# Second y1 buffer for the drain steps, with the y1 store semaphore split by step parity

A Trainium2 kernel in raw Bass, reviewed for correctness before it was run.

## The reference

~~~python
import numpy as np
import jax
import jax.numpy as jnp
def _softmax(x, axis=-1):
    return jax.nn.softmax(x, axis=axis)
def _gelu(x):
    return jax.nn.gelu(x, approximate=True)
def _silu(x):
    return jax.nn.silu(x)
def _sigmoid(x):
    return jax.nn.sigmoid(x)
def _layernorm(x, axis=-1, eps=1e-5):
    m = jnp.mean(x, axis=axis, keepdims=True)
    v = jnp.var(x, axis=axis, keepdims=True)
    return (x - m) / jnp.sqrt(v + eps)
def _scatter_add(tgt, idx, src, axis=0):
    return tgt.at[idx].add(src)
def _segment_sum(src, seg, n):
    return jax.ops.segment_sum(src, seg, n)
kernel_name = 'mk_conv_seq_d2_conv_nchw256_8c8d96'
def setup_inputs(seed: int = 0):
    np.random.seed(seed)
    _w = jnp.asarray
    def _rec_inputs():
        import jax
        import jax.numpy as jnp
        _gk = jax.random.key(seed)
        x = -0.0002928 + 1 * jax.random.normal(jax.random.fold_in(_gk, 1), (4, 256, 64, 64), jnp.float32)
        return x
    x = _rec_inputs()
    def _L0_conv_setup():
        import jax, jax.numpy as jnp
        import numpy as np
        from jax import lax
        B, C, H, W = (4, 256, 64, 64)
        DN = ('NCHW', 'OIHW', 'NCHW')
        key = jax.random.key(seed)
        k1, k2, k3, k4, k5 = jax.random.split(key, 5)
        x = jax.random.normal(k1, (B, C, H, W), dtype=jnp.float32)
        w1 = jax.random.normal(k2, (128, C, 7, 7), dtype=jnp.float32) * 0.02
        b1 = jax.random.normal(k3, (128,), dtype=jnp.float32) * 0.02
        w2 = jax.random.normal(k4, (49, 128, 1, 1), dtype=jnp.float32) * 0.02
        b2 = jax.random.normal(k5, (49,), dtype=jnp.float32) * 0.02
        return {'x': x, 'w1': w1, 'b1': b1, 'w2': w2, 'b2': b2}
    _L0_conv_all = _L0_conv_setup()
    _L0_conv_in = {k: v for k, v in _L0_conv_all.items() if k in ('w1', 'b1', 'w2', 'b2', )}
    del _L0_conv_all
    def _L1_conv_setup():
        import jax, jax.numpy as jnp
        import numpy as np
        EPS = 1e-05
        def _conv(x, w, stride=1, pad=0):
            return jax.lax.conv_general_dilated(x, w, window_strides=(stride, stride), padding=[(pad, pad), (pad, pad)], dimension_numbers=('NCHW', 'OIHW', 'NCHW'))
        def _bn_train(x, gamma, beta):
            mean = x.mean(axis=(0, 2, 3), keepdims=True)
            var = x.var(axis=(0, 2, 3), keepdims=True)
            xn = (x - mean) * jax.lax.rsqrt(var + EPS)
            return gamma[None, :, None, None] * xn + beta[None, :, None, None]
        key = jax.random.key(seed)
        ks = jax.random.split(key, 4)
        N, Cin, H, W = (32, 256, 56, 56)
        mid = 64
        return {'x': jax.random.normal(ks[0], (N, Cin, H, W), jnp.float32), 'w1': jax.random.normal(ks[1], (mid, Cin, 1, 1), jnp.float32), 'g1': jnp.ones((mid,), jnp.float32), 'b1': jnp.zeros((mid,), jnp.float32), 'w2': jax.random.normal(ks[2], (mid, mid, 3, 3), jnp.float32), 'g2': jnp.ones((mid,), jnp.float32), 'b2': jnp.zeros((mid,), jnp.float32), 'w3': jax.random.normal(ks[3], (4 * mid, mid, 1, 1), jnp.float32), 'g3': jnp.ones((4 * mid,), jnp.float32), 'b3': jnp.zeros((4 * mid,), jnp.float32)}
    _L1_conv_all = _L1_conv_setup()
    _L1_conv_in = {k: v for k, v in _L1_conv_all.items() if k in ('w1', 'g1', 'b1', 'w2', 'g2', 'b2', 'w3', 'g3', 'b3', )}
    del _L1_conv_all
    return {
        "x": x,
        "L0_conv_w1": _L0_conv_in["w1"],
        "L0_conv_b1": _L0_conv_in["b1"],
        "L0_conv_w2": _L0_conv_in["w2"],
        "L0_conv_b2": _L0_conv_in["b2"],
        "L1_conv_w1": _L1_conv_in["w1"],
        "L1_conv_g1": _L1_conv_in["g1"],
        "L1_conv_b1": _L1_conv_in["b1"],
        "L1_conv_w2": _L1_conv_in["w2"],
        "L1_conv_g2": _L1_conv_in["g2"],
        "L1_conv_b2": _L1_conv_in["b2"],
        "L1_conv_w3": _L1_conv_in["w3"],
        "L1_conv_g3": _L1_conv_in["g3"],
        "L1_conv_b3": _L1_conv_in["b3"],
    }
def reference(x, L0_conv_w1, L0_conv_b1, L0_conv_w2, L0_conv_b2, L1_conv_w1, L1_conv_g1, L1_conv_b1, L1_conv_w2, L1_conv_g2, L1_conv_b2, L1_conv_w3, L1_conv_g3, L1_conv_b3):
    import jax
    import jax.numpy as jnp
    def _L0_conv_ref(x, w1, b1, w2, b2):
        import jax, jax.numpy as jnp
        import numpy as np
        from jax import lax
        B, C, H, W = (4, 256, 64, 64)
        DN = ('NCHW', 'OIHW', 'NCHW')
        k = lax.conv_general_dilated(x, w1, window_strides=(1, 1), padding=[(6, 6), (6, 6)], rhs_dilation=(2, 2), dimension_numbers=DN) + b1[None, :, None, None]
        k = lax.conv_general_dilated(k, w2, window_strides=(1, 1), padding=[(0, 0), (0, 0)], dimension_numbers=DN) + b2[None, :, None, None]
        attn = jax.nn.softmax(k, axis=1)
        xp = jnp.pad(x, ((0, 0), (0, 0), (6, 6), (6, 6)))
        shifts = jnp.stack([xp[:, :, 2 * u:2 * u + x.shape[2], 2 * v:2 * v + x.shape[3]] for u in range(7) for v in range(7)], axis=1)
        return jnp.einsum('bkchw,bkhw->bchw', shifts, attn)
    def _L1_conv_ref(x, w1, g1, b1, w2, g2, b2, w3, g3, b3):
        import jax, jax.numpy as jnp
        import numpy as np
        EPS = 1e-05
        def _conv(x, w, stride=1, pad=0):
            return jax.lax.conv_general_dilated(x, w, window_strides=(stride, stride), padding=[(pad, pad), (pad, pad)], dimension_numbers=('NCHW', 'OIHW', 'NCHW'))
        def _bn_train(x, gamma, beta):
            mean = x.mean(axis=(0, 2, 3), keepdims=True)
            var = x.var(axis=(0, 2, 3), keepdims=True)
            xn = (x - mean) * jax.lax.rsqrt(var + EPS)
            return gamma[None, :, None, None] * xn + beta[None, :, None, None]
        residual = x
        h = jax.nn.relu(_bn_train(_conv(x, w1, 1, 0), g1, b1))
        h = jax.nn.relu(_bn_train(_conv(h, w2, 1, 1), g2, b2))
        h = _bn_train(_conv(h, w3, 1, 0), g3, b3)
        return jax.nn.relu(h + residual)
    def _gn(v, G=32, eps=1e-5):
        B_, C_, H_, W_ = v.shape
        g = v.reshape(B_, G, C_ // G, H_, W_)
        m = jnp.mean(g, axis=(2, 3, 4), keepdims=True)
        s = jnp.var(g, axis=(2, 3, 4), keepdims=True)
        return ((g - m) / jnp.sqrt(s + eps)).reshape(v.shape)
    def _ln_c(v, eps=1e-6):
        m = jnp.mean(v, axis=1, keepdims=True)
        s = jnp.var(v, axis=1, keepdims=True)
        return (v - m) / jnp.sqrt(s + eps)
    def _ln_t(v, eps=1e-5):
        m = jnp.mean(v, axis=-1, keepdims=True)
        s = jnp.var(v, axis=-1, keepdims=True)
        return (v - m) / jnp.sqrt(s + eps)
    def _to_tokens(v):
        B_, C_, H_, W_ = v.shape
        return v.reshape(B_, C_, H_ * W_).transpose(0, 2, 1)
    def _from_tokens(t, like):
        B_, C_, H_, W_ = like.shape
        return t.transpose(0, 2, 1).reshape(B_, C_, H_, W_)
    x = _L0_conv_ref(x, L0_conv_w1, L0_conv_b1, L0_conv_w2, L0_conv_b2)
    x = _L1_conv_ref(x, L1_conv_w1, L1_conv_g1, L1_conv_b1, L1_conv_w2, L1_conv_g2, L1_conv_b2, L1_conv_w3, L1_conv_g3, L1_conv_b3)
    return x
_drawn_inputs = setup_inputs
def setup_inputs(seed=0):
    import zlib
    import numpy as np
    out = dict(_drawn_inputs(seed))
    spreads = {'L1_conv_g1': (1.0, 0.2),
     'L1_conv_b1': (0.0, 0.1),
     'L1_conv_g2': (1.0, 0.2),
     'L1_conv_b2': (0.0, 0.1),
     'L1_conv_g3': (1.0, 0.2),
     'L1_conv_b3': (0.0, 0.1)}
    factors = {'L0_conv_b1': 8.0}
    for name, (base, spread) in spreads.items():
        noise = np.random.default_rng([zlib.crc32(name.encode()), seed]).standard_normal(out[name].shape)
        drawn = base * np.exp(spread * noise) if base else spread * noise
        out[name] = jnp.asarray(drawn.astype(out[name].dtype))
    for name, factor in factors.items():
        out[name] = (out[name] * factor).astype(out[name].dtype)
    return out
~~~

## The kernel before

This version passed the check below.

Parts that the change does not touch are left out, as marked.

~~~python
from contextlib import ExitStack
import numpy as np
import concourse.bass as bass
from concourse import mybir
F32 = mybir.dt.float32
F32R = mybir.dt.float32r
ALU = mybir.AluOpType
ACT = mybir.ActivationFunctionType
AX_X = mybir.AxisListType.X
P = 128
B, C, H, W = 4, 256, 64, 64
CB = C // P
K = 7
KK = K * K
KP = KK - 1
MID0 = 128
SH, SW = H // 2, W // 2
SPX = SH * SW
HALF = SPX // 2
HR = SH // 2
PAD = K // 2
NT = SH // 4
MID1 = 64
STEPS = 4 * B
EPS = 1e-5
H2_DVE = 2
X1_SLOTS = 6
PAIRS = 2 * B
XC = W + 2 * PAD + 2
XLEN = SH * XC + 6
NF = K * KP
BANK = 10 * KP
JN = SW // 4 + 1
SIG = 4 * JN * 16
TWO, ONE, MINUS, HALF1, MHALF, ZERO, INF = range(7)
TAPS = {TWO: (0, 1), ONE: (2, 3), MINUS: (4, 5), HALF1: (6, 7), MHALF: (8, 9), ZERO: (10, 11), INF: (12,)}
NW = 13
DIRECT = {0: 10, 3: 12, 4: 11}
PART, WHOLE = 0, 1
SUMS = {3: [(PART, 0, 4.0, 2, 0), (PART, 1, 4.0, 3, 1), (WHOLE, 0, 2.0, 1, 0),
# ... lines 41 to 45 left out
WHOLES = [t[1] for v in (3, 6) for t in SUMS[v] if t[0] == WHOLE]
MADE = {3: len(SUMS[3]), 6: len(SUMS[3]) + len(SUMS[6])}
WHOLE_AT = [n + 1 for n, t in enumerate(SUMS[3] + SUMS[6]) if t[0] == WHOLE]
ORDER = [(TWO, 0), (ONE, 0), (MINUS, 0), (TWO, 1), (ONE, 1), (MINUS, 1), (HALF1, 0), (MHALF, 0), (HALF1, 1), (MHALF, 1),
         (ZERO, 0), (INF, 0), (ZERO, 1), (INF, 1)]
BANKS = {TWO: 0, ONE: 1, MINUS: 2, HALF1: 1, MHALF: 2, ZERO: 0, INF: 1}
CHUNKS = len(ORDER)
NCHUNK = PAIRS * CHUNKS
RING = 5
XBUFS = 3
XT_SLOTS = 6
TBUFS = 2
SLOTS = CHUNKS // 2
LAG = 3
DRAIN = STEPS - LAG
PXB = 12 * SW
TSTRIDE = PXB + 4
PXSTRIDE = 2 * NT * TSTRIDE - 4
BANDS = P * (PXSTRIDE + 4)
WIN = 10
def window(h, t):
    return max(4 * t - PAD, HR * h), min(4 * t + 4 + PAD, HR * h + HR)
TILES = [[t for t in range(NT) if window(h, t)[0] < window(h, t)[1]] for h in range(2)]
UNITS = [(h, t) for h in range(2) for t in TILES[h]]
# ... lines 70 to 74 left out
BY_POOL = (ONE, MINUS)
# ... lines 76 to 79 left out
def build(nc, x, w1, b1, w2, b2, v1, g1, c1, v2, g2, c2, v3, g3, c3, out):
    bands = nc.dram_tensor("bands", (BANDS,), F32, kind="Internal").ap()
    x1_dram = nc.dram_tensor("x1_dram", (STEPS, CB, P, SPX), F32, kind="Internal").ap()
    y1_dram = nc.dram_tensor("y1_dram", (STEPS, MID1, SPX), F32, kind="Internal").ap()
    top = ExitStack()
    with top:
        def sem(name):
            return top.enter_context(nc.semaphore(name))
        def sb(stack, name, shape, dt=F32):
            return stack.enter_context(nc.sbuf_tensor(name, shape, dt))
        ps = top.enter_context(nc.psum_tensor("ps", [P, 8, 512], F32))
# ... lines 91 to 119 left out
        w2raw = sb(l0a, "w2raw", [KK, P])
        v1raw = sb(l0a, "v1raw", [MID1, C])
        b1s = sb(l0a, "b1s", [P, 1])
        b1bc = sb(l0a, "b1bc", [P, P])
# ... lines 124 to 132 left out
        band_lo = sb(l0b, "band_lo", [P, 4, WIN, SW], F32R)
        x1 = sb(l0b, "x1", [P, CB, HALF])
        x1_hi = sb(l0b, "x1_hi", [P, CB, HALF], F32R)
        x1_lo = sb(l0b, "x1_lo", [P, CB, HALF], F32R)
        y1 = sb(l0b, "y1", [MID1, 2, HALF])
        logit = sb(l0b, "logit", [P, 4, BANK])
        me = sb(l0b, "me", [P, BANK])
# ... lines 140 to 150 left out
        v3_lo = sb(l1, "v3_lo", [P, 2, C], F32R)
        v3raw = sb(l1, "v3raw", [P, CB, 2, MID1])
        v2raw = sb(l1, "v2raw", [MID1, 2, MID1 * 9])
        stats = sb(l1, "stats", [P, 16, 6])
        mv = sb(l1, "mv", [P, 16])
        scale = sb(l1, "scale", [P, 4])
        shift = sb(l1, "shift", [P, 4])
        l0d = ExitStack()
        xq2 = sb(l0d, "xq2", [P, 4, CB, 8, W])
        xT2_hi = sb(l0d, "xT2_hi", [P, NT, C], F32R)
        xT2_lo = sb(l0d, "xT2_lo", [P, NT, C], F32R)
        band2_hi = sb(l0d, "band2_hi", [P, NT, WIN, SW], F32R)
        band2_lo = sb(l0d, "band2_lo", [P, NT, WIN, SW], F32R)
        x1_2 = sb(l0d, "x1_2", [P, CB, HALF])
        x1_2_hi = sb(l0d, "x1_2_hi", [P, CB, HALF], F32R)
        x1_2_lo = sb(l0d, "x1_2_lo", [P, CB, HALF], F32R)
        l0d.close()
        h2s = ExitStack()
        h2_hi = sb(h2s, "h2_hi", [P, 8, SPX], F32R)
        h2_lo = sb(h2s, "h2_lo", [P, 8, SPX], F32R)
        stats3 = sb(h2s, "stats3", [P, CB, 32, 6])
        h2s.close()
        h1_hi = sb(l1, "h1_hi", [P, B, 2, SH + 1, SW + 2], F32R)
        h1_lo = sb(l1, "h1_lo", [P, B, 2, SH + 1, SW + 2], F32R)
        x1in = sb(l1, "x1in", [P, X1_SLOTS, 4, SPX])
        l1.close()
        outs = [y[:, 4 * k:4 * k + 4, :].rearrange("p i e -> p (i e)").rearrange("p (r c) -> p r c", c=W) for k in range(2)]
        zeroed, consts, masked = sem("zeroed"), sem("consts"), sem("masked")
        small_loaded, bn_loaded, w1_loaded = sem("small_loaded"), sem("bn_loaded"), [sem("w1_loaded0"), sem("w1_loaded1")]
# ... lines 180 to 187 left out
        sig_hi_done, sig_lo_done, chunk_done = sem("sig_hi_done"), sem("sig_lo_done"), sem("chunk_done")
        comb_done, spilled, add_done = sem("comb_done"), sem("spilled"), sem("add_done")
        max_done, sub_done, exp_done = sem("max_done"), sem("sub_done"), sem("exp_done")
        norm_done, probs_done = sem("norm_done"), sem("probs_done")
        scattered, raw_loaded = sem("scattered"), [sem("raw_loaded0"), sem("raw_loaded1")]
        bt_done, band_hi_done, band_lo_done = sem("bt_done"), sem("band_hi_done"), sem("band_lo_done")
        xq_loaded = [sem("xq_loaded0"), sem("xq_loaded1")]
        xq2_loaded = [sem(f"xq2_loaded{i}") for i in range(4)]
        xt_done, xT_hi_done, xT_lo_done = sem("xt_done"), sem("xT_hi_done"), sem("xT_lo_done")
        unit_done, x1_hi_done, x1_done, x1_lo_done = sem("unit_done"), sem("x1_hi_done"), sem("x1_done"), sem("x1_lo_done")
        y_done, yhalf_done, y1_done = sem("y_done"), sem("yhalf_done"), sem("y1_done")
        y1_stat = sem("y1_stat")
        x1_stored, y1_stored = [sem("x1_stored0"), sem("x1_stored1")], sem("y1_stored")
        v_loaded = sem("v_loaded")
        y_loaded, borders, corners, vt_done, v_hi_done, v_lo_done = sem("y_loaded"), sem("borders"), sem("corners"), sem("vt_done"), sem("v_hi_done"), sem("v_lo_done")
        bn_dve, bn_pe, bn_act = sem("bn_dve"), sem("bn_pe"), sem("bn_act")
        relu1, h1_hi_done, h1_lo_done = sem("relu1"), sem("h1_hi_done"), sem("h1_lo_done")
        relu2, h2_hi_done, h2_lo_done, h2_lo_pool = sem("relu2"), sem("h2_hi_done"), sem("h2_lo_done"), sem("h2_lo_pool")
        c2_done, c2_copied, c2_stat = sem("c2_done"), sem("c2_copied"), sem("c2_stat")
        c3_done, c3_stat = sem("c3_done"), sem("c3_stat")
        f_done, f_added, f_out = sem("f_done"), sem("f_added"), sem("f_out")
        x1_back = [sem(f"x1_back{k}") for k in range(X1_SLOTS)]
        out_stored = [sem("out_stored0"), sem("out_stored1")]
        block = top.enter_context(nc.Block())
        def schedule(q):
# ... lines 213 to 245 left out
        def wait_slot(eng, g, t):
            if g >= DRAIN:
                if g > DRAIN:
                    eng.wait_ge(unit_done, len(UNITS) * (g - 1) + last_unit(t) + 1)
                else:
                    eng.wait_ge(chunk_done, NCHUNK)
            elif t >= 4:
                eng.wait_ge(unit_done, len(UNITS) * g + last_unit(t - 4) + 1)
            elif g:
                eng.wait_ge(unit_done, len(UNITS) * (g - 1) + last_unit(t + 4) + 1)
        def band_at(g, t):
# ... lines 257 to 270 left out
                return
            before = NT * g + 2 * pt + 1 - XT_SLOTS
            if before >= 0:
                eng.wait_ge(unit_done, len(UNITS) * (before // NT) + last_unit(before % NT) + 1)
        def late(g, h):
            return 2 * g + h >= 2 * DRAIN - 1
        def second(g, h):
            return g >= DRAIN and h == 1
        def psX(g, h):
            return [ps[:, 0, :], ps[:, 1, :]] if second(g, h) else [ps[:, 3, :], ps[:, 4, :]]
        def x1_of(g, h):
            return (x1_2, x1_2_hi, x1_2_lo) if second(g, h) else (x1, x1_hi, x1_lo)
        def before_half(g, h):
            if g > DRAIN:
                return 2 * g + h - 1
            return None if second(g, h) else 2 * g + h
        turns = []
        def take(kind, g, i):
            late = [t for t in turns if t[4]]
            now = (kind, g, i) == ("proj", DRAIN - 1, 1) or g >= DRAIN
            turns.append((kind, g, i, (2, 5, 6, 7)[len(late) % 4] if now else 5 + len(turns) % 3, now))
        for q in range(2 * PAIRS):
            conv, first, image, tail, coming, soft = schedule(q)
            for kind, of, i in (("band", image, 0), ("x", image, 0), ("band", image, 1), ("band", image, 2),
                                ("proj", tail, 1), ("x", image, 1), ("band", image, 3), ("band", image, 4),
                                ("x", image, 2), ("band", image, 5), ("band", image, 6), ("x", image, 3),
                                ("band", image, 7), ("proj", image, 0)):
                if of is not None:
                    take(kind, of, i)
        for g in range(DRAIN, STEPS):
            if g == DRAIN + 1:
                take("proj", g - 1, 1)
            for t in range(NT):
                if t % 2 == 0:
                    take("x", g, t // 2)
                if t == 2 and g != DRAIN + 1:
                    take("proj", g - 1, 1)
                take("band", g, t)
            take("proj", g, 0)
        take("proj", STEPS - 1, 1)
        turn_of = {t[0:3]: n for n, t in enumerate(turns)}
        def turn_bank(kind, g, i):
            return ps[:, turns[turn_of[kind, g, i]][3], :]
        def take_bank(eng, kind, g, i):
            n = turn_of[kind, g, i]
            held = [t for t in turns[0:n] if t[3] == turns[n][3]]
            if held:
                before, gb, ib = held[-1][0:3]
                if before == "band":
                    eng.wait_ge(band_lo_done, NT * gb + ib + 1)
                elif before == "x":
                    eng.wait_ge(xT_lo_done, 4 * gb + ib + 1)
                else:
                    eng.wait_ge(y1_done, 2 * gb + ib + 1)
            else:
                if g >= DRAIN - 1:
                    eng.wait_ge(comb_done, COMBOS * PAIRS)
            return turn_bank(kind, g, i)
        def h1_part(h1, i, a):
            return h1[64 * a:64 * a + 64, i // 2, i % 2, a:a + SH, 1:SW + 1]
# ... lines 331 to 338 left out
        def v2_of(rows, ty):
            at = (ty % 2) * 3 * MID1
            return psR[ty // 2][rows, at:at + 3 * MID1].rearrange("p (t m) -> p t m", m=MID1)
        def v2_blocks(v):
            even, odd = slice(0, MID1), slice(MID1, P)
            return [(v[even, 0:3, even], 1), (v[even, 0:3, odd], 0), (v[even, 3:6, odd], 2),
                    (v[odd, 0:3, even], 0), (v[odd, 3:6, even], 2), (v[odd, 3:6, odd], 1)]
        @block.sync
        def _(sp):
# ... lines 348 to 383 left out
            def load_xq(g, pt):
                if g == DRAIN + 1:
                    sp.wait_ge(chunk_done, NCHUNK)
                elif g > DRAIN + 1:
                    sp.wait_ge(xt_done, 4 * (g - 1) + pt + 1)
                elif pt >= 2:
                    sp.wait_ge(xt_done, 4 * g + pt - 1)
                elif g:
                    sp.wait_ge(xt_done, 4 * (g - 1) + pt + 3)
                else:
# ... lines 394 to 419 left out
                sp.wait_ge(scattered, 64 * (g // 2 + 1))
                if g:
                    sp.wait_ge(bt_done, NT * (g - 1) + (5 if h == 0 else NT))
                else:
                    sp.wait_ge(chunk_done, 1)
                src = bass.AP(tensor=bands.tensor, offset=(8 * h + g % 2) * TSTRIDE,
                              ap=[[PXSTRIDE, P], [2 * TSTRIDE, 4], [1, PXB]])
                sp.dma_start(raw[:, 4 * h:4 * h + 4, :], src).then_inc(raw_loaded[h], 16)
            def store_y(g):
                sp.wait_ge(y1_done, 2 * g + 2)
                n, a, b = g // 4, (g // 2) % 2, g % 2
                if g >= STEPS - LAG:
                    sp.dma_start(y[64 * a:64 * a + 64, 2 * n + b, :], y1[:, :, :].rearrange("m h e -> m (h e)")).then_inc(y1_stored, 16)
                else:
                    sp.dma_start(y1_dram[g], y1[:, :, :].rearrange("m h e -> m (h e)")).then_inc(y1_stored, 16)
            def load_y(i):
                n, a, b = i // 4, (i // 2) % 2, i % 2
                sp.wait_ge(y1_stored, 16 * (i + 1))
                sp.dma_start(y[64 * a:64 * a + 64, 2 * n + b, :], y1_dram[i]).then_inc(y_loaded, 16)
            def half(q):
                conv, first, image, tail, coming, soft = schedule(q)
                if soft is not None:
                    spill(soft, 0)
                if image is not None:
                    load_xq(image, 2)
                if q % 2 == 1 and conv is not None:
                    load_x(2 * conv + XBUFS)
                if tail is not None:
                    store_y(tail)
                if image is not None:
# ... lines 450 to 485 left out
                load_y(i)
            store_y(DRAIN + 1)
            for i in range(4, STEPS - LAG):
                load_y(i)
            store_y(DRAIN + 2)
            for h in range(2):
                sp.wait_ge(x1_stored[h], 16 * STEPS)
            def load_x1(u):
                n, cb = u // 2, u % 2
                sp.dma_start(x1in[:, u % X1_SLOTS, :, :], x1_dram[4 * n:4 * n + 4, cb].rearrange("s p e -> p s e")
                             ).then_inc(x1_back[u % X1_SLOTS], 16)
            sp.wait_ge(y1_stat, 2 * STEPS)
            sp.wait_ge(y1_stored, 16 * STEPS)
            for u in range(X1_SLOTS):
                load_x1(u)
            for u in range(8):
                store_out(sp, u)
                if u + X1_SLOTS < 8:
                    load_x1(u + X1_SLOTS)
            for k in range(2):
                sp.wait_ge(out_stored[k], 16 * 8)
        @block.gpsimd
        def _(pool):
            for t in (ident[:, :], gavg[:, :], up[:, :, :], dn[:, :, :], smx[:, :, :]):
                pool.memset(t, 0.0).then_inc(consts, 1)
# ... lines 511 to 525 left out
            def signal(k):
# ... lines 527 to 533 left out
                pool.tensor_tensor(whole[:, k % TBUFS, :].rearrange("p (m b) -> p m b", b=2), two[:, :, 1, :], two[:, :, 0, :],
                                   ALU.add if point == ONE else ALU.subtract).then_inc(sig_pool, 1)
            def sig_lo(k):
                pool.wait_ge(sig_hi_done, k + 1)
# ... lines 538 to 581 left out
                    sig_lo(3)
                    signal(4)
                filter_lo(i)
            for k in range(NCHUNK):
                slot(k)
            pool.wait_ge(chunk_done, NCHUNK)
            pool.wait_ge(sig_lo_done, NCHUNK)
            for t in (v2_hi, v2_lo, v3_hi, v3_lo):
                pool.memset(t[:, :, :].bitcast(F32), 0.0).then_inc(corners, 1)
            pool.wait_ge(unit_done, len(UNITS) * STEPS)
            pool.wait_ge(y_done, 2 * STEPS)
            pool.wait_ge(x1_stored[1], 16 * STEPS)
            for i, (a, e) in enumerate(((1, 0), (0, SH))):
                if i:
                    pool.wait_ge(borders, 2)
                for t in (h1_hi, h1_lo):
                    pool.memset(t[64 * a:64 * a + 64, :, :, e, 1:SW + 1].bitcast(F32), 0.0).then_inc(borders, 1)
            pool.wait_ge(borders, 4)
            for t in (h1_hi, h1_lo):
                for e in (0, SW + 1):
                    pool.memset(t[:, :, :, :, e:e + 1].bitcast(F32), 0.0).then_inc(borders, 1)
            for i in range(H2_DVE, 8):
                pool.wait_ge(h2_hi_done, i + 1)
                pool.tensor_tensor(h2_lo[:, i, :], y[:, i, :], h2_hi[:, i, :].bitcast(F32), ALU.subtract
                                   ).then_inc(h2_lo_pool, 1)
        @block.scalar
        def _(act):
            def copy(dst, src):
                return act.activation(dst, src, ACT.Copy)
            act.wait_ge(prep_pe, 3)
            for kb in range(CB):
                copy(v1pack[:, kb, 0:MID1], psXT[:, kb * MID1:(kb + 1) * MID1]).then_inc(v1_hi_done, 1)
            act.wait_ge(consts, 11)
            def sig_hi(k):
                made(act, k)
                if k >= RING:
                    act.wait_ge(chunk_done, k - RING + 1)
                copy(split(k, 0), positions(whole[:, k % TBUFS, :], 0, 2)).then_inc(sig_hi_done, 1)
            def whole_hi(i):
                cb, j = divmod(i, len(WHOLES))
                act.wait_ge(wmade, MADE[6] * cb + WHOLE_AT[j])
                copy(w_hi[:, cb, WHOLES[j], :], wsum[:, i % 3, :]).then_inc(wsum_hi_done, 1)
            for i in range(CB * K):
                cb, v = divmod(i, K)
                act.wait_ge(weff_done, i + 1)
                if v in DIRECT:
                    copy(w_hi[:, cb, DIRECT[v], :], psW[i % 4][:, 0:NF]).then_inc(whi_done, 1)
                if cb:
                    act.wait_ge(wmade, MADE[3] if v <= 3 else MADE[6])
                copy(wf[:, v, :], psW[i % 4][:, 0:NF]).then_inc(wf_done, 1)
                if 1 <= i <= RING - 3:
                    sig_hi(i - 1)
# ... lines 634 to 643 left out
            def x_hi(g, h):
# ... lines 645 to 647 left out
                for cb in range(CB):
                    copy(x1_of(g, h)[1][:, cb, :], psX(g, h)[cb]).then_inc(x1_hi_done, 1)
            def x_out(g, h):
                if g > DRAIN:
                    act.wait_ge(x1_stored[h], 16 * g)
                elif h == 1 and g < DRAIN:
                    act.wait_ge(x1_stored[0], 16 * (g + 1))
                elif h == 0 and g:
                    act.wait_ge(x1_stored[1], 16 * g)
                for cb in range(CB):
                    if late(g, h):
                        act.wait_ge(x1_lo_done, 4 * g + 2 * h + cb + 1)
                    copy(x1_of(g, h)[0][:, cb, :], psX(g, h)[cb]).then_inc(x1_done, 1)
                act.wait_ge(x1_done, 4 * g + 2 * h + 2)
                act.dma_start(x1_dram[g][:, :, h * HALF:(h + 1) * HALF].rearrange("b p e -> p b e"),
                              x1_of(g, h)[0][:, :, :]).then_inc(x1_stored[h], 16)
            def xT(g, pt):
                act.wait_ge(xt_done, 4 * g + pt + 1)
                wait_xT(act, g, pt)
                copy(xT_pair(g, pt)[0], turn_bank("x", g, pt).rearrange("p (t c) -> p t c", c=C)).then_inc(xT_hi_done, 1)
            def bandhi(g, t):
                act.wait_ge(bt_done, NT * g + t + 1)
                wait_slot(act, g, t)
                lo, hi = band_cols(t)
                copy(by_fours(band_at(g, t)[0][:, band_rows(t), :]), window_of(turn_bank("band", g, t)[:, lo:hi])).then_inc(band_hi_done, 1)
            def yhalf(g, h):
                act.wait_ge(y_done, 2 * g + h + 1)
                if g:
                    act.wait_ge(y1_stored, 16 * g)
                copy(y1[:, h, :], turn_bank("proj", g, h)[MID1:P, :]).then_inc(yhalf_done, 1)
            def exponentials(s):
                act.wait_ge(sub_done, s + 1)
                act.activation(probs[:, :, :, 0], smx[:, 1, :].rearrange("p (w r) -> p w r", r=4), ACT.Exp, scale=-1.0).then_inc(exp_done, 1)
                act.activation(probs[:, :, :, 1:KK], probs[:, :, :, 1:KK], ACT.Exp).then_inc(exp_done, 1)
            def half(q):
                conv, first, image, tail, coming, soft = schedule(q)
                for part in range(2 * SLOTS):
                    if part == 0 and tail is not None:
                        x_hi(tail, 1)
                        x_out(tail, 1)
                    if image is not None:
                        if part in (0, 2, 4):
# ... lines 690 to 734 left out
            def prepare():
                act.wait_ge(corners, 4)
                act.wait_ge(vt_done, 2)
                for a in range(2):
                    rows = slice(64 * a, 64 * a + 64)
                    for dst, ty in v2_blocks(v2_hi)[3 * a:3 * a + 3]:
                        copy(dst, v2_of(rows, ty)).then_inc(v_hi_done, 1)
                    copy(v3_hi[rows, a, :], psR[1][rows, C:2 * C]).then_inc(v_hi_done, 1)
            for q in range(2 * PAIRS):
                half(q)
# ... lines 745 to 747 left out
            yhalf(STEPS - 1, 1)
            x_out(STEPS - 1, 1)
            def root(i, k):
                act.wait_ge(bn_dve, k)
                act.activation(mv[:, 8:10], mv[:, 6:8], ACT.Sqrt).then_inc(bn_act, 1)
            root(1, BN1_ROOT)
            act.wait_ge(bn_dve, BN1_END)
            act.wait_ge(y_loaded, 16 * (STEPS - LAG))
            act.wait_ge(unit_done, len(UNITS) * STEPS)
            act.wait_ge(x1_stored[1], 16 * STEPS)
            for i in range(8):
                if i == 6:
                    act.wait_ge(y1_stored, 16 * STEPS)
                act.activation(y[:, i, :], y[:, i, :], ACT.Relu, bias=shift[:, 0:1], scale=scale[:, 0:1]).then_inc(relu1, 1)
                act.wait_ge(relu1, i + 1)
                for a in range(2):
                    copy(h1_part(h1_hi, i, a), y_part(i, a)).then_inc(h1_hi_done, 1)
            act.wait_ge(h1_lo_done, 16)
            for k in range(16):
                act.wait_ge(c2_done, k + 1)
                copy(y[:, k // 2, (k % 2) * HALF:(k % 2 + 1) * HALF], ps[:, k % 8, :]).then_inc(c2_copied, 1)
            root(2, BN2_ROOT)
            act.wait_ge(bn_dve, BN2_END)
            for i in range(8):
                if i == 0:
                    act.wait_ge(c2_copied, 16)
                act.activation(y[:, i, :], y[:, i, :], ACT.Relu, bias=shift[:, 1:2], scale=scale[:, 1:2]).then_inc(relu2, 1)
                act.wait_ge(relu2, i + 1)
                copy(h2_hi[:, i, :], y[:, i, :]).then_inc(h2_hi_done, 1)
            root(3, BN3_ROOT)
            act.wait_ge(bn_dve, BN3_END)
            for u in range(8):
                cb = u % 2
                for k in range(8):
# ... lines 782 to 785 left out
                    act.activation(outs[u % 2][:, 32 * h + a:32 * h + 32:2, b::2],
                                   x1in[:, u % X1_SLOTS, 2 * a + b, h * HALF:(h + 1) * HALF].rearrange("p (r c) -> p r c", c=SW),
                                   ACT.Relu, bias=shift[:, 2 + cb:3 + cb]).then_inc(f_out, 1)
        @block.tensor
        def _(pe):
# ... lines 791 to 797 left out
            for kb in range(CB):
                pe.transpose(psXT[:, kb * MID1:(kb + 1) * MID1], v1raw[:, kb * P:(kb + 1) * P],
                             ident[0:MID1, 0:MID1]).then_inc(prep_pe, 1)
            pe.wait_ge(prep_dve, 3)
            pe.matmul(psB[:, 0:KP], b1bc[:, :], w2T[:, :], start=True, stop=False)
# ... lines 803 to 865 left out
            def unit(g, i):
# ... lines 867 to 885 left out
                mm.then_inc(unit_done, 1)
            def proj(g, h):
                bank = take_bank(pe, "proj", g, h)
                for cb in range(CB):
# ... lines 890 to 971 left out
            pe.wait_ge(bn_dve, BN1_STAT)
            pe.matmul(ps[:, 7, 0:2], gavg[0:MID1, :], mv[0:MID1, 0:2], start=True, stop=True).then_inc(bn_pe, 1)
            pe.wait_ge(v_lo_done, 8)
            pe.wait_ge(v_hi_done, 8)
# ... lines 976 to 1014 left out
        def _(dve):
# ... lines 1016 to 1019 left out
            for i, cols in enumerate((ident[:, 14::16], ident[:, 0::16], ident[:, 0:16], ident[:, P - 16:P],
                                      ident[:, 15::16], ident[:, 1::16])):
                dve.tensor_reduce(edge[:, i:i + 1], cols, AX_X, ALU.add).then_inc(edge_done, 1)
            dve.wait_ge(edge_done, 6)
            dve.tensor_tensor(edge[:, 0:2], edge[:, 0:2], edge[:, 4:6], ALU.add).then_inc(edge_done, 1)
            dve.wait_ge(edge_done, 7)
            dve.tensor_scalar(edge[:, 0:4], edge[:, 0:4], -1.0, 1.0, ALU.mult, ALU.add).then_inc(edge_done, 1)
            dve.wait_ge(edge_done, 8)
            for f in range(4):
# ... lines 1029 to 1041 left out
            for kb in range(CB):
                minus(v1pack[:, kb, MID1:P], psXT[:, kb * MID1:(kb + 1) * MID1],
                      v1pack[:, kb, 0:MID1].bitcast(F32)).then_inc(v1_lo_done, 1)
            dve.wait_ge(prep_pe, 4)
            dve.tensor_copy(bias[:, 3 * KP:7 * KP].rearrange("p (r k) -> p r k", k=KP),
                            psB[:, 0:KP].unsqueeze(1).to_broadcast([P, 4, KP])).then_inc(prep_dve, 1)
            counted = [0]
            def filter_op(out, factor, a, b):
                if counted[0]:
                    dve.wait_ge(wmade, counted[0])
                dve.scalar_tensor_tensor(out=out, in0=a, scalar=factor, in1=b, op0=ALU.mult, op1=ALU.add).then_inc(wmade, 1)
                counted[0] += 1
            def filters(cb, v):
# ... lines 1055 to 1063 left out
            def signal(k):
# ... lines 1065 to 1072 left out
                def make(factor, a, b, done):
                    dve.scalar_tensor_tensor(out=dst, in0=a, scalar=factor, in1=b, op0=ALU.mult, op1=ALU.add).then_inc(done, 1)
                if point == TWO:
                    dve.wait_ge(x_loaded[i % XBUFS], 16 * (i // XBUFS + 1))
# ... lines 1077 to 1085 left out
            def a_of(i):
# ... lines 1087 to 1090 left out
                dve.scalar_tensor_tensor(out=flat[:, 0:n], in0=flat[:, 0:n], scalar=-2.0, in1=flat[:, 2:n + 2],
                                         op0=ALU.mult, op1=ALU.add).then_inc(a_done, 1)
            def b_of(i):
                dve.wait_ge(a_done, i + 1)
# ... lines 1095 to 1097 left out
                dve.scalar_tensor_tensor(out=pairs2.rearrange("p (m c) -> p m c", c=4), in0=a, scalar=-0.25, in1=b,
                                         op0=ALU.mult, op1=ALU.add).then_inc(b_done, 1)
            def signal_slot(k):
                if k + RING - 1 < NCHUNK:
# ... lines 1102 to 1121 left out
            def combine(s, i):
# ... lines 1123 to 1131 left out
                if i < C_TWO:
                    dst, src, factor = {C_ONE: (me[:, :], bias[:, :], -2 / 3), C_SUM: (mo[:, :], me[:, :], -2 / 9),
                                        C_DIFF: (me[:, :], me[:, :], 2 / 9)}[i]
                elif i < C_HALF:
                    y = i - C_TWO
                    dst, src, factor = logit[:, y, :], (me if y % 2 else mo)[:, :], 2 / 45 * 2 ** y
                else:
# ... lines 1139 to 1141 left out
                    dst = src = logit[:, y, :]
                dve.scalar_tensor_tensor(out=dst, in0=m, scalar=factor, in1=src, op0=ALU.mult, op1=ALU.add).then_inc(comb_done, 1)
            def softmax_top(s):
                dve.wait_ge(spilled, 64 * (s + 1))
                dve.wait_ge(comb_done, COMBOS * (s + 1))
                for i, (t, r0) in enumerate(((up, 4), (dn, 3))):
# ... lines 1148 to 1150 left out
                    dve.scalar_tensor_tensor(out=part, in0=t[:, :, :], scalar=edge[:, i:i + 1], in1=part,
                                             op0=ALU.mult, op1=ALU.add).then_inc(add_done, 1)
                dve.wait_ge(add_done, 2 * s + 2)
                lg = logit[:, :, 3 * KP:7 * KP].rearrange("p w (r k) -> p w r k", k=KP)
# ... lines 1155 to 1161 left out
            def softmax_end(s):
                dve.wait_ge(exp_done, 2 * s + 2)
                m = smx[:, 0:2, :].rearrange("p i (w r) -> p i w r", r=4)
                dve.tensor_reduce(m[:, 0], probs[:, :, :, :], AX_X, ALU.add).then_inc(norm_done, 1)
                dve.wait_ge(norm_done, 3 * s + 1)
                dve.reciprocal(smx[:, 1, :], smx[:, 0, :]).then_inc(norm_done, 1)
# ... lines 1168 to 1184 left out
            def xT(g, pt):
                dve.wait_ge(xT_hi_done, 4 * g + pt + 1)
                wait_xT(dve, g, pt)
                hi, lo = xT_pair(g, pt)
                minus(lo, turn_bank("x", g, pt).rearrange("p (t c) -> p t c", c=C), hi.bitcast(F32)).then_inc(xT_lo_done, 1)
            def bandlo(g, t):
                dve.wait_ge(band_hi_done, NT * g + t + 1)
                wait_slot(dve, g, t)
                lo, hi = band_cols(t)
                at = band_at(g, t)
                minus(by_fours(at[1][:, band_rows(t), :]), window_of(turn_bank("band", g, t)[:, lo:hi]),
                      by_fours(at[0][:, band_rows(t), :].bitcast(F32))).then_inc(band_lo_done, 1)
            def y_out(g, h):
                dve.wait_ge(yhalf_done, 2 * g + h + 1)
                dve.tensor_tensor(y1[:, h, :], turn_bank("proj", g, h)[0:MID1, :], y1[:, h, :], ALU.add).then_inc(y1_done, 1)
                dve.wait_ge(y1_done, 2 * g + h + 1)
                dve.bn_stats(stats1[:, 2 * g + h, :], y1[:, h, :]).then_inc(y1_stat, 1)
            def half(q):
                conv, first, image, tail, coming, soft = schedule(q)
                combos = ({10: (C_ONE,), 12: (C_SUM, C_DIFF)} if q % 2 == 0 else
                          {0: (C_TWO, C_TWO + 1), 2: (C_TWO + 2, C_TWO + 3), 4: (C_HALF, C_HALF + 1, C_HALF + 2), 6: (C_HALF + 3,),
                           8: (C_MHALF, C_MHALF + 1), 10: (C_MHALF + 2, C_MHALF + 3), 12: (C_ZERO,)})
                for part in range(2 * SLOTS):
                    if part == 0 and soft is not None:
                        combine(soft, C_INF)
                    if part in (0, 7) and tail is not None:
                        y_out(tail, part // 7)
                    if image is not None:
                        if part in (1, 3, 5):
# ... lines 1214 to 1284 left out
            def affine(i, width, var, mean, gamma, beta, roots):
                link(dve.tensor_scalar(mv[:, 6:8], var, EPS, None, ALU.add))
                dve.wait_ge(bn_act, roots)
                sc, sh = scale[:, i:i + width], shift[:, i:i + width]
# ... lines 1289 to 1292 left out
            def norm(i, pes):
# ... lines 1294 to 1297 left out
                link(dve.scalar_tensor_tensor(out=mv[:, 4:5], in0=mv[:, 3:4], scalar=mv[:, 3:4], in1=mv[:, 1:2],
                                              op0=ALU.mult, op1=ALU.add))
                dve.wait_ge(bn_pe, pes + 1)
                link(dve.tensor_copy(mv[:, 5:6], ps[:, 7, 0:1]))
                affine(i, 1, mv[:, 5:6].to_broadcast([P, 2]), mv[:, 2:3], bn[:, 2 * i:2 * i + 1],
                       bn[:, 2 * i + 1:2 * i + 2], i + 1)
            dve.wait_ge(bn_loaded, 16 * 12)
            dve.wait_ge(y1_stat, 2 * STEPS)
            dve.wait_ge(x1_stored[0], 16 * STEPS)
            dve.wait_ge(x1_stored[1], 16 * STEPS)
            link(dve.bn_aggr(mv[0:MID1, 0:2], stats1[:, :, :].rearrange("p k e -> p (k e)")))
            dve.wait_ge(bn_pe, 1)
            link(dve.tensor_scalar(mv[:, 2:4], ps[:, 7, 0:2], 2.0, None, ALU.mult))
            affine(0, 1, mv[:, 3:4].to_broadcast([P, 2]), mv[:, 2:3], bn[:, 0:1], bn[:, 1:2], 1)
            for i in range(8):
                for a in range(2):
                    dve.wait_ge(h1_hi_done, 2 * i + a + 1)
                    minus(h1_part(h1_lo, i, a), y_part(i, a), h1_part(h1_hi, i, a).bitcast(F32)).then_inc(h1_lo_done, 1)
            for k in range(16):
                dve.wait_ge(c2_copied, k + 1)
                dve.bn_stats(stats[:, k, :], y[:, k // 2, (k % 2) * HALF:(k % 2 + 1) * HALF]).then_inc(c2_stat, 1)
            dve.wait_ge(c2_stat, 16)
            norm(1, 2)
            for i in range(H2_DVE):
                dve.wait_ge(h2_hi_done, i + 1)
                minus(h2_lo[:, i, :], y[:, i, :], h2_hi[:, i, :].bitcast(F32)).then_inc(h2_lo_done, 1)
            for k in range(64):
                dve.wait_ge(c3_done, k + 1)
                dve.bn_stats(stats3[:, k % 2, k // 2, :], ps[:, k % 8, :]).then_inc(c3_stat, 1)
            dve.wait_ge(c3_stat, 64)
            for cb in range(CB):
                link(dve.bn_aggr(mv[:, 2 * cb:2 * cb + 2], stats3[:, cb, :, :].rearrange("p k e -> p (k e)")))
            affine(2, 2, mv[:, 1:4:2], mv[:, 0:4:2], bn[:, 4:6], bn[:, 6:8], 3)
            for k in range(64):
# ... lines 1332 to 1335 left out
                dve.wait_ge(f_done, k + 1)
                part = x1in[:, u % X1_SLOTS, sub, h * HALF:(h + 1) * HALF]
                dve.scalar_tensor_tensor(out=part, in0=ps[:, k % 8, :], scalar=scale[:, 2 + cb:3 + cb], in1=part,
                                         op0=ALU.mult, op1=ALU.add).then_inc(f_added, 1)
BN1_STAT, BN1_ROOT, BN1_END = 1, 3, 7
BN2_MEAN, BN2_VAR, BN2_ROOT, BN2_END = 8, 11, 13, 17
BN3_ROOT, BN3_END = 20, 24
_INS = ["x", "L0_conv_w1", "L0_conv_b1", "L0_conv_w2", "L0_conv_b2", "L1_conv_w1", "L1_conv_g1", "L1_conv_b1",
        "L1_conv_w2", "L1_conv_g2", "L1_conv_b2", "L1_conv_w3", "L1_conv_g3", "L1_conv_b3"]
def kernel(**inputs):
# ... lines 1346 to 1349 left out
    for name in _INS:
        a = np.ascontiguousarray(inputs[name])
        arrays[f"in_{name}"] = a
        args.append(nc.dram_tensor(f"in_{name}", a.shape, mybir.dt.from_np(a.dtype), kind="ExternalInput").ap())
    args.append(nc.dram_tensor("out_0", (B, C, H, W), F32, kind="ExternalOutput").ap())
# ... lines 1355 to 1358 left out
~~~

## The change

In the last three steps the projection result `y1` becomes double buffered. Odd drain steps use a new tile `y1_2`, laid over convolution memory that is free by then, so the ScalarE half-copy of one step need not wait for the previous step's store. `y1_stored` becomes two semaphores, one per step parity, so that each store can be waited for by itself. The later writers of the memory under `y1_2` (the `h1` border memsets and the `h1_lo` writes) get waits for its last store and last statistics read.

~~~diff
--- before.py
+++ after.py
@@ -163,8 +163,9 @@
         band2_lo = sb(l0d, "band2_lo", [P, NT, WIN, SW], F32R)
         x1_2 = sb(l0d, "x1_2", [P, CB, HALF])
         x1_2_hi = sb(l0d, "x1_2_hi", [P, CB, HALF], F32R)
         x1_2_lo = sb(l0d, "x1_2_lo", [P, CB, HALF], F32R)
+        y1_2 = sb(l0d, "y1_2", [MID1, 2, HALF])
         l0d.close()
         h2s = ExitStack()
         h2_hi = sb(h2s, "h2_hi", [P, 8, SPX], F32R)
         h2_lo = sb(h2s, "h2_lo", [P, 8, SPX], F32R)
@@ -196,9 +197,9 @@
         xt_done, xT_hi_done, xT_lo_done = sem("xt_done"), sem("xT_hi_done"), sem("xT_lo_done")
         unit_done, x1_hi_done, x1_done, x1_lo_done = sem("unit_done"), sem("x1_hi_done"), sem("x1_done"), sem("x1_lo_done")
         y_done, yhalf_done, y1_done = sem("y_done"), sem("yhalf_done"), sem("y1_done")
         y1_stat = sem("y1_stat")
-        x1_stored, y1_stored = [sem("x1_stored0"), sem("x1_stored1")], sem("y1_stored")
+        x1_stored, y1_stored = [sem("x1_stored0"), sem("x1_stored1")], [sem("y1_stored0"), sem("y1_stored1")]
         v_loaded = sem("v_loaded")
         y_loaded, borders, corners, vt_done, v_hi_done, v_lo_done = sem("y_loaded"), sem("borders"), sem("corners"), sem("vt_done"), sem("v_hi_done"), sem("v_lo_done")
         bn_dve, bn_pe, bn_act = sem("bn_dve"), sem("bn_pe"), sem("bn_act")
         relu1, h1_hi_done, h1_lo_done = sem("relu1"), sem("h1_hi_done"), sem("h1_lo_done")
@@ -279,8 +280,10 @@
         def psX(g, h):
             return [ps[:, 0, :], ps[:, 1, :]] if second(g, h) else [ps[:, 3, :], ps[:, 4, :]]
         def x1_of(g, h):
             return (x1_2, x1_2_hi, x1_2_lo) if second(g, h) else (x1, x1_hi, x1_lo)
+        def y1_of(g):
+            return y1_2 if g >= DRAIN and g % 2 else y1
         def before_half(g, h):
             if g > DRAIN:
                 return 2 * g + h - 1
             return None if second(g, h) else 2 * g + h
@@ -428,14 +431,14 @@
             def store_y(g):
                 sp.wait_ge(y1_done, 2 * g + 2)
                 n, a, b = g // 4, (g // 2) % 2, g % 2
                 if g >= STEPS - LAG:
-                    sp.dma_start(y[64 * a:64 * a + 64, 2 * n + b, :], y1[:, :, :].rearrange("m h e -> m (h e)")).then_inc(y1_stored, 16)
+                    sp.dma_start(y[64 * a:64 * a + 64, 2 * n + b, :], y1_of(g)[:, :, :].rearrange("m h e -> m (h e)")).then_inc(y1_stored[g % 2], 16)
                 else:
-                    sp.dma_start(y1_dram[g], y1[:, :, :].rearrange("m h e -> m (h e)")).then_inc(y1_stored, 16)
+                    sp.dma_start(y1_dram[g], y1[:, :, :].rearrange("m h e -> m (h e)")).then_inc(y1_stored[g % 2], 16)
             def load_y(i):
                 n, a, b = i // 4, (i // 2) % 2, i % 2
-                sp.wait_ge(y1_stored, 16 * (i + 1))
+                sp.wait_ge(y1_stored[i % 2], 16 * (i // 2 + 1))
                 sp.dma_start(y[64 * a:64 * a + 64, 2 * n + b, :], y1_dram[i]).then_inc(y_loaded, 16)
             def half(q):
                 conv, first, image, tail, coming, soft = schedule(q)
                 if soft is not None:
@@ -494,9 +497,10 @@
                 n, cb = u // 2, u % 2
                 sp.dma_start(x1in[:, u % X1_SLOTS, :, :], x1_dram[4 * n:4 * n + 4, cb].rearrange("s p e -> p s e")
                              ).then_inc(x1_back[u % X1_SLOTS], 16)
             sp.wait_ge(y1_stat, 2 * STEPS)
-            sp.wait_ge(y1_stored, 16 * STEPS)
+            for h in range(2):
+                sp.wait_ge(y1_stored[h], 16 * STEPS // 2)
             for u in range(X1_SLOTS):
                 load_x1(u)
             for u in range(8):
                 store_out(sp, u)
@@ -590,8 +594,10 @@
                 pool.memset(t[:, :, :].bitcast(F32), 0.0).then_inc(corners, 1)
             pool.wait_ge(unit_done, len(UNITS) * STEPS)
             pool.wait_ge(y_done, 2 * STEPS)
             pool.wait_ge(x1_stored[1], 16 * STEPS)
+            pool.wait_ge(y1_stored[1], 16 * STEPS // 2)
+            pool.wait_ge(y1_stat, 2 * STEPS)
             for i, (a, e) in enumerate(((1, 0), (0, SH))):
                 if i:
                     pool.wait_ge(borders, 2)
                 for t in (h1_hi, h1_lo):
@@ -671,11 +677,13 @@
                 lo, hi = band_cols(t)
                 copy(by_fours(band_at(g, t)[0][:, band_rows(t), :]), window_of(turn_bank("band", g, t)[:, lo:hi])).then_inc(band_hi_done, 1)
             def yhalf(g, h):
                 act.wait_ge(y_done, 2 * g + h + 1)
-                if g:
-                    act.wait_ge(y1_stored, 16 * g)
-                copy(y1[:, h, :], turn_bank("proj", g, h)[MID1:P, :]).then_inc(yhalf_done, 1)
+                if g > DRAIN:
+                    act.wait_ge(y1_stored[g % 2], 16 * (g // 2))
+                elif 0 < g < DRAIN:
+                    act.wait_ge(y1_stored[(g - 1) % 2], 16 * ((g + 1) // 2))
+                copy(y1_of(g)[:, h, :], turn_bank("proj", g, h)[MID1:P, :]).then_inc(yhalf_done, 1)
             def exponentials(s):
                 act.wait_ge(sub_done, s + 1)
                 act.activation(probs[:, :, :, 0], smx[:, 1, :].rearrange("p (w r) -> p w r", r=4), ACT.Exp, scale=-1.0).then_inc(exp_done, 1)
                 act.activation(probs[:, :, :, 1:KK], probs[:, :, :, 1:KK], ACT.Exp).then_inc(exp_done, 1)
@@ -756,9 +764,10 @@
             act.wait_ge(unit_done, len(UNITS) * STEPS)
             act.wait_ge(x1_stored[1], 16 * STEPS)
             for i in range(8):
                 if i == 6:
-                    act.wait_ge(y1_stored, 16 * STEPS)
+                    for h in range(2):
+                        act.wait_ge(y1_stored[h], 16 * STEPS // 2)
                 act.activation(y[:, i, :], y[:, i, :], ACT.Relu, bias=shift[:, 0:1], scale=scale[:, 0:1]).then_inc(relu1, 1)
                 act.wait_ge(relu1, i + 1)
                 for a in range(2):
                     copy(h1_part(h1_hi, i, a), y_part(i, a)).then_inc(h1_hi_done, 1)
@@ -1195,11 +1204,11 @@
                 minus(by_fours(at[1][:, band_rows(t), :]), window_of(turn_bank("band", g, t)[:, lo:hi]),
                       by_fours(at[0][:, band_rows(t), :].bitcast(F32))).then_inc(band_lo_done, 1)
             def y_out(g, h):
                 dve.wait_ge(yhalf_done, 2 * g + h + 1)
-                dve.tensor_tensor(y1[:, h, :], turn_bank("proj", g, h)[0:MID1, :], y1[:, h, :], ALU.add).then_inc(y1_done, 1)
+                dve.tensor_tensor(y1_of(g)[:, h, :], turn_bank("proj", g, h)[0:MID1, :], y1_of(g)[:, h, :], ALU.add).then_inc(y1_done, 1)
                 dve.wait_ge(y1_done, 2 * g + h + 1)
-                dve.bn_stats(stats1[:, 2 * g + h, :], y1[:, h, :]).then_inc(y1_stat, 1)
+                dve.bn_stats(stats1[:, 2 * g + h, :], y1_of(g)[:, h, :]).then_inc(y1_stat, 1)
             def half(q):
                 conv, first, image, tail, coming, soft = schedule(q)
                 combos = ({10: (C_ONE,), 12: (C_SUM, C_DIFF)} if q % 2 == 0 else
                           {0: (C_TWO, C_TWO + 1), 2: (C_TWO + 2, C_TWO + 3), 4: (C_HALF, C_HALF + 1, C_HALF + 2), 6: (C_HALF + 3,),
@@ -1308,8 +1317,9 @@
             link(dve.bn_aggr(mv[0:MID1, 0:2], stats1[:, :, :].rearrange("p k e -> p (k e)")))
             dve.wait_ge(bn_pe, 1)
             link(dve.tensor_scalar(mv[:, 2:4], ps[:, 7, 0:2], 2.0, None, ALU.mult))
             affine(0, 1, mv[:, 3:4].to_broadcast([P, 2]), mv[:, 2:3], bn[:, 0:1], bn[:, 1:2], 1)
+            dve.wait_ge(y1_stored[1], 16 * STEPS // 2)
             for i in range(8):
                 for a in range(2):
                     dve.wait_ge(h1_hi_done, 2 * i + a + 1)
                     minus(h1_part(h1_lo, i, a), y_part(i, a), h1_part(h1_hi, i, a).bitcast(F32)).then_inc(h1_lo_done, 1)
~~~

## The check

The check is the build for the chip, then a run in the instruction-level simulator with its race detector on. The run must end, and the outputs must be finite and agree with the reference within bounds. The ways it can end:

A. it passes
B. a data race: two accesses to the same memory (SBUF, PSUM or DRAM) that nothing orders, a PSUM bank conflict among them
C. a semaphore race: a wait that different increments can meet, or an increment or clear that is not ordered with a wait and can change what the wait sees
D. deadlock or hang: instructions wait on each other for ever, whether the build finds the cycle, the simulator stops, or the run times out
E. NaN or inf turns up in an output or on the way
F. wrong values: finite, but they differ from the reference by more than the check allows
G. a read of memory that was never written or still holds another tile's data, or an access out of bounds
H. the build refuses the kernel: no space, an operand or instruction that the hardware rules do not allow, or a check of the builder such as low-precision accumulation
I. the chip stops the program with an error

## The review, before the run

The constants are STEPS = 16, LAG = 3 and DRAIN = 13. `y1_of` gives `y1_2` for g = 13 and 15, and `y1` for g = 0..12 and 14.

**Store counts.** Even and odd steps number eight each, so each semaphore ends at 128, which is `16 * STEPS // 2`.
- For 0 < g < 13, `yhalf` waits `y1_stored[(g - 1) % 2]` at `16 * ((g + 1) // 2)`. At g = 1 this is [0] ≥ 16, at g = 2 it is [1] ≥ 16, and at g = 12 it is [1] ≥ 96 (six odd stores, 1..11). Each is exactly the store of g-1.
- g = 13 has no wait, because `y1_2` is new there.
- g = 14 waits [0] ≥ 112. Those are the seven even stores through 12, the last one to read `y1`.
- g = 15 waits [1] ≥ 112. Those are the seven odd stores through 13, the last one to read `y1_2`.
- `load_y(i)` waits `16 * (i // 2 + 1)`. i = 11 gives 96 and i = 12 gives 112, both right.

**Semaphore races.** Two stores in flight on one semaphore would make partial counts ambiguous. Store 13 follows `yhalf(13)`, which follows ACT's wait for store 11 in `yhalf(12)`. Store 14 follows the wait for 12, and store 15 the wait for 13. Stores 12 and 13 may overlap, but on different semaphores.

**Reuse against bn_stats.** `dve.bn_stats(... y1_of(g)[:, h, :])` is not covered by the store. The next writer of the same buffer is two steps later in the drain. Its projection depends on later DVE work (`bandlo`, the x1 low split), so DVE has passed the read. This is looser than before.

**Memory under y1_2, later use.** The tiles before it in `l0d` take 16384 + 2·8192 + 2·10240 + 3·4096 = 65536 bytes, so `y1_2` covers 65536..69632. `h1_hi` and `h1_lo` take 35904 bytes each from the same base, so `y1_2` lies wholly in `h1_lo`, below `x1in` at 71808.
- The Pool border memsets now wait `y1_stored[1]` at 128 and `y1_stat` at 32.
- The DVE `h1_lo` writes follow `y1_stat` and the new `y1_stored[1]` wait.
- ACT writes only `h1_hi` there.
- `stats3` shares the bytes much later.
- `y1` itself is guarded before `load_x1` by both store semaphores and `y1_stat`.

**Memory under y1_2, earlier use.** This deserves the least trust, since the allocations below it are not shown. The `l1` tiles below `l0d` come to about 49 KB, so `y1_2` sits about 115 to 119 KB above the `l1` base. The shapes in use suggest about 140 KB or more of filters, input buffers and signal rings, which would place the address inside convolution memory if `l1` starts at its base.

`yhalf(13, 0)` follows ACT's own `chunk_done` NCHUNK wait in `wait_slot`, which closes signals, splits and matmuls. It also follows PE's `comb_done` wait in `take_bank`. A softmax tile at that address could still race; `logit` and `me` belong to `l0b`, which appears to lie higher.

**y rows.** Stores 13..15 write `y[..., 6]` and `y[..., 7]`. ACT waits for both semaphores at i == 6. DVE reads `y` after `h1_hi_done`.

**Deadlock.** The replaced `yhalf` waits ask for no later stores than before. The new Pool and DVE waits need store 15, which SP issues after `y1_done` 32, already produced by DVE. There is no cycle.

**Build.** `l0d` grows by 4096 bytes but stays below the end of `h1_lo`, so the peak is unchanged. All visible uses of `y1_stored` are indexed. A stale use in a hidden line would fail the build.

**Numerics and reads.** The arithmetic is unchanged, and both halves of `y1_2` are written before they are read.

Chances: A 86, B 7, C 2, D 1, E 0.5, F 1, G 1, H 1, I 0.5.

Forecast: A

## The result

The version passed the check. It also gave the right result on a Trainium2 chip.

## An earlier try

An earlier version of this change failed with a data race:

~~~text
RaceCondition: Single-core race (core 0)
WRITE(h1_lo) without proper synchronization with prior op READ(y1_2) that updates y1_stored1 to 128, but this WRITE only waited on y1_stored1 >= 112. The prior op is SDMA packets on HWDGE queue of SP (qSPDynamicHW) engines 0,1,2,3,4,5,6,7,8,9,10,11,12,13,14,15 (#292 on engine 0).
Prior Instruction I-570 :  SP DMACopy wait:S[y1_done]>=32 out=[dt.float32@y_set+531456:[[8192, 64], [1, 1024]]] in=[dt.float32@y1_2_set:[[1024, 64], [1, 1024]]] queue=qSPDynamicHW mode=Copy oob_is_err=True cce_op=AluOpType.bypass single_packet=False ant_dge_precooked=False  update:S[y1_stored1]+=16
Current Instruction I-1137 :  PL Memset out=[dt.float32@h1_lo_set+1089:[[8976, 64], [1122, 8], [1, 32]]] mode=Const constant=0  update:S[borders]++1
~~~

From that version to this one:

~~~diff
--- before.py
+++ after.py
@@ -589,18 +589,20 @@
             for k in range(NCHUNK):
                 slot(k)
             pool.wait_ge(chunk_done, NCHUNK)
             pool.wait_ge(sig_lo_done, NCHUNK)
             for t in (v2_hi, v2_lo, v3_hi, v3_lo):
                 pool.memset(t[:, :, :].bitcast(F32), 0.0).then_inc(corners, 1)
             pool.wait_ge(unit_done, len(UNITS) * STEPS)
             pool.wait_ge(y_done, 2 * STEPS)
             pool.wait_ge(x1_stored[1], 16 * STEPS)
+            pool.wait_ge(y1_stored[1], 16 * STEPS // 2)
+            pool.wait_ge(y1_stat, 2 * STEPS)
             for i, (a, e) in enumerate(((1, 0), (0, SH))):
                 if i:
                     pool.wait_ge(borders, 2)
                 for t in (h1_hi, h1_lo):
                     pool.memset(t[64 * a:64 * a + 64, :, :, e, 1:SW + 1].bitcast(F32), 0.0).then_inc(borders, 1)
             pool.wait_ge(borders, 4)
             for t in (h1_hi, h1_lo):
                 for e in (0, SW + 1):
                     pool.memset(t[:, :, :, :, e:e + 1].bitcast(F32), 0.0).then_inc(borders, 1)
@@ -1310,18 +1312,19 @@
                        bn[:, 2 * i + 1:2 * i + 2], i + 1)
             dve.wait_ge(bn_loaded, 16 * 12)
             dve.wait_ge(y1_stat, 2 * STEPS)
             dve.wait_ge(x1_stored[0], 16 * STEPS)
             dve.wait_ge(x1_stored[1], 16 * STEPS)
             link(dve.bn_aggr(mv[0:MID1, 0:2], stats1[:, :, :].rearrange("p k e -> p (k e)")))
             dve.wait_ge(bn_pe, 1)
             link(dve.tensor_scalar(mv[:, 2:4], ps[:, 7, 0:2], 2.0, None, ALU.mult))
             affine(0, 1, mv[:, 3:4].to_broadcast([P, 2]), mv[:, 2:3], bn[:, 0:1], bn[:, 1:2], 1)
+            dve.wait_ge(y1_stored[1], 16 * STEPS // 2)
             for i in range(8):
                 for a in range(2):
                     dve.wait_ge(h1_hi_done, 2 * i + a + 1)
                     minus(h1_part(h1_lo, i, a), y_part(i, a), h1_part(h1_hi, i, a).bitcast(F32)).then_inc(h1_lo_done, 1)
             for k in range(16):
                 dve.wait_ge(c2_copied, k + 1)
                 dve.bn_stats(stats[:, k, :], y[:, k // 2, (k % 2) * HALF:(k % 2 + 1) * HALF]).then_inc(c2_stat, 1)
             dve.wait_ge(c2_stat, 16)
             norm(1, 2)
~~~

## Why

**The memory under `y1_2` when `h1` is written.** This place decided the earlier try. That version lacked both new Pool waits and the new DVE wait, and the race detector stopped it. The tool paired the SP store of `y1_2` with a Pool memset of `h1_lo`, which "only waited on y1_stored1 >= 112".

The overlap can be counted. The eight `l0d` tiles before `y1_2` take 65536 bytes, so `y1_2` covers 65536..69632 from the shared base. `h1_hi` takes 35904 bytes, so those bytes are elements 7408..8431 of the 8976 in an `h1_lo` row.

The memset in the message starts at +1089 = 32·34+1, which is `e = SH` and `a = 0`. Its run in slice 6 is 7821..7852, inside `y1_2`. `y1_2` has 64 partitions, so the memset with `a = 1` misses it.

The value 112 fits a chain. Pool waited `x1_stored[1]` at 256. ACT issues the last of those stores in `x_out(STEPS - 1, 1)`, after its own wait in `yhalf(15, ...)`, and 16·(15 // 2) = 112. Nothing on Pool's path covered store 15 itself.

`pool.wait_ge(y1_stored[1], 16 * STEPS // 2)` closes this. The eight odd stores give 128, so the wait passes only after store 15 has landed.

**The last statistics read.** The store waits only for `y1_done`, while `bn_stats` reads `y1_2` after that on DVE. The store semaphore therefore says nothing about the read. `pool.wait_ge(y1_stat, 2 * STEPS)` covers it. Dropping that line alone is not run.

**The DVE wait.** `dve.wait_ge(y1_stored[1], 16 * STEPS // 2)` arrived together with the Pool waits, so the runs do not show that it is needed. By count only slices 6 and 7 of `h1_lo` touch `y1_2`. The `minus` for those follows `h1_hi_done` increments that ACT makes after its own `i == 6` wait on both semaphores.

**Reuse in the drain.** Step 13 takes fresh `y1_2`. Step 14 reuses `y1` after step 12, with [0] at 112 (seven even stores). Step 15 reuses `y1_2` after step 13, with [1] at 112 (seven odd stores). Using `(g + 1) // 2` in the `g > DRAIN` branch would make step 15 ask [1] for 128, which is its own store. That store waits for `y1_done` 32, which needs `yhalf(15, ...)`: a hang, not run.

**Counts elsewhere.** `load_y(i)` asks for `16 * (i // 2 + 1)`, the store of step i itself. Had `16 * (i + 1)` stayed on the split semaphores, i = 7 would ask [1] for 128. SP runs `load_y(7)` before it issues `store_y(DRAIN + 2)`, so it would wait on a store still ahead of it in its own stream. This is not run.

**Mixed increments.** Stores 12 and 13 may overlap, but they use different semaphores. Each store before step 13 follows ACT's wait for the one before it, store 13 follows the wait for 11, store 14 the wait for 12 and store 15 the wait for 13, so no value mixes two stores.

**Not settled.** What the convolution phase kept under `y1_2` before step 13 rests on lines left out. The clean run shows that the detector found no race there, not which wait gives the order.

## On a chip

This version also gave the right result on a Trainium2 chip, so the correct output of the simulator run was matched there at least once. How many chip runs were made, and whether the time saved by the second buffer appears there, is not shown.

## The review in hindsight

The forecast A was right. The deciding step was placing `y1_2` by byte count: "`y1_2` lies wholly in `h1_lo`, below `x1in` at 71808". It then asked who writes those bytes next, and named the Pool memsets with their waits on `y1_stored[1]` at 128 and `y1_stat` at 32. The earlier try failed on the first of these, the store of `y1_2` against a Pool memset of `h1_lo`; its message does not mention the statistics read.

The review put the least trust elsewhere, in the earlier use of the bytes by the convolution phase. Its "about 140 KB or more" was an estimate over lines left out, and it said so. The earlier try points to the later use as the fragile side.

One refinement was open to it. It rightly said that the DVE writes follow `y1_stat` and the new DVE wait; carrying the byte range down to slices 6 and 7 also shows that ACT's `i == 6` wait already stands before them.

## What to carry to other kernels

When a new buffer is laid over memory that a later phase uses, turn its byte range into elements and partitions of the later tile, and list every engine and DMA queue that writes there. Each of those writers needs a path to the buffer's last DMA read and, separately, to its last compute read; here a wait that reached 112 of 128 was a race. When one DMA semaphore is split by parity, recount every wait against the stores of that parity, and check that none of the stores it needs depends on the wait itself.
